# A change to a kernel

A Trainium2 kernel in raw Bass. Each change is traced through the code before it is run; then its result is given, and at the end why.

## The inputs

From the reference program:

~~~python
kernel_name = 'mk_hybrid_d1_jaxref_r8_0af0e0'
~~~

The reference program's inputs, by name, type and shape:

~~~text
L0_attn_a_x: float32 [2, 2048, 128]
L0_attn_a_w_a: float32 [128, 128]
L0_attn_a_w_x: float32 [128, 128]
L0_attn_a_w_out: float32 [128, 64]
L0_attn_a_mat_v_real: float32 [64, 64]
L0_attn_a_mat_v_imag: float32 [64, 64]
L0_attn_a_last_hidden_real: float32 [64]
L0_attn_a_last_hidden_imag: float32 [64]
L0_attn_b_W_qkv: float32 [384, 128]
L0_attn_b_W_out: float32 [128, 128]
L0_ffn_norm_weight: float32 [128]
L0_ffn_router_weight: float32 [16, 128]
L0_ffn_router_bias: float32 [16]
L0_ffn_fc1_weight: float32 [16, 512, 128]
L0_ffn_fc1_bias: float32 [16, 512]
L0_ffn_fc2_weight: float32 [16, 128, 512]
L0_ffn_fc2_bias: float32 [16, 128]
~~~

## The kernel

This version passes the check below. Parts that the changes do not touch are left out, as marked.

~~~python
from contextlib import ExitStack
import concourse.bass as bass
from concourse import mybir
F32 = mybir.dt.float32
BF16 = mybir.dt.bfloat16
F16 = mybir.dt.float16
I32 = mybir.dt.int32
U32 = mybir.dt.uint32
ALU = mybir.AluOpType
ACT = mybir.ActivationFunctionType
AX = mybir.AxisListType
P = 128
EPS = 1e-5
class Count:
    def __init__(self, engine, sem):
        self.engine, self.sem, self.n = engine, sem, 0
    def did(self, instruction):
        instruction.then_inc(self.sem, 1)
        self.n += 1
    def settle(self):
        self.engine.wait_ge(self.sem, self.n)
    def step(self, instruction):
        self.did(instruction)
        self.settle()
def build(nc, x, wa, wx, wo, vr, vi, vrT, viT, h0r, h0i, wqkvT, woutT, nw, rwT, rb, f1T, f1b, f2T, f2b, out):
    NB, LT, D = x.shape
    INNER = vr.shape[0]
    NTOK = NB * LT
    NT = NTOK // P
    TPG = 4
    NG = NT // TPG
    GW = TPG * P
    NK = LT // GW
    LEVELS = LT.bit_length() - 1
    NE = rwT.shape[1]
    NF = f1T.shape[2]
    FT = NF // P
    CAP = NTOK // NE
    TW = D + NE
    AW = D + 1
    NCH = P // NE
    tab = [nc.dram_tensor(f"tab{f}", [NTOK, TW], F32).ap() for f in range(2)]
    acc = [[nc.dram_tensor(f"acc{f}{i}", [NTOK, AW], F32).ap() for i in range(2)] for f in range(2)]
    cntd = [nc.dram_tensor(f"cntd{f}", [P, GW], F32).ap() for f in range(2)]
    with ExitStack() as ctx:
        def sb(name, shape, dt=F32):
            return ctx.enter_context(nc.sbuf_tensor(name, shape, dt))
        def sem(name):
            return ctx.enter_context(nc.semaphore(name))
        ps = ctx.enter_context(nc.psum_tensor("ps", [P, 8, GW], F32))
        xs = sb("xs", [P, NT, D])
        xT = sb("xT", [P, NTOK])
        tb = sb("tb", [P, NT, TW])
        tbf = tb[:, :, :].rearrange("p a b -> p (a b)")
        ident = sb("ident", [P, P])
# ... lines 56 to 60 left out
        waT = sb("waT", [P, 4, INNER])
        VV = sb("VV", [INNER, 4, INNER])
        RT = sb("RT", [P, P])
        Rm = sb("Rm", [P, P])
        XX = sb("XX", [P, 2, P])
        Zm = sb("Zm", [P, P])
        aI = sb("aI", [P, 2, P])
        BD = sb("BD", [P, 3, P])
        nrm = sb("nrm", [P, 4])
        arena = sb("arena", [P, 18440])
        off = [0]
        def carve(n):
            off[0] += n
            return arena[:, off[0] - n:off[0]]
        av = carve(2 * LT).rearrange("p (c t) -> p c t", c=2)
        lev = carve(2 * LT).rearrange("p (c t) -> p c t", c=2)
        SS = carve(2 * LT).rearrange("p (c t) -> p c t", c=2)
        XC = carve(2 * (LT + 1)).rearrange("p (c t) -> p c t", c=2)
        sq = carve(4 * GW).rearrange("p (c t) -> p c t", c=4)
        assert off[0] <= 18440
        mag = tbf[:, 0:2 * GW].rearrange("p (c t) -> p c t", c=2)
        rt2 = tbf[:, 2 * GW:4 * GW].rearrange("p (c t) -> p c t", c=2)
        rec = tbf[:, 4 * GW:5 * GW]
        MB = tbf[:, 3600:3600 + 3 * 2 * D].rearrange("p (i b d) -> p i b d", i=3, b=NB)
# ... lines 85 to 95 left out
        before = sb("before", [P, P], F16)
# ... lines 97 to 110 left out
        L = carve(GW)
# ... lines 112 to 121 left out
        RX = 8
        XE = carve(RX * 2 * TW).rearrange("p (r h w) -> p r h w", r=RX, h=2)
# ... lines 124 to 128 left out
        HD = 8
        NH = D // HD
# ... lines 131 to 135 left out
        KV = carve(3 * GW).rearrange("p (r t) -> p r t", r=3)
        ST = carve(2 * HD * GW).rearrange("p (r i t) -> p r i t", r=2, i=HD)
# ... lines 138 to 140 left out
        WV = carve(HD * P).rearrange("p (i h a) -> p i h a", i=HD, h=NH)
        assert off[0] <= 18440
        RS = tbf[:, HD * GW:(HD + 1) * GW]
        QS = tbf[:, 0:HD * GW].rearrange("p (i t) -> p i t", i=HD)
        wb_in = sem("wb_in")
        ND = 7
        NORMED = (0, NG, NG + ND, 2 * NG + ND)
# ... lines 148 to 167 left out
        NR = 32
        BITS = 10
        NCOUNT = NR + 2
        x_in = [sem(f"x_in{g}") for g in range(NG)]
        wab_in, inv_in, wo_in, h0_in = sem("wab_in"), sem("inv_in"), sem("wo_in"), sem("h0_in")
        stored = sem("stored")
        consts = sem("consts")
        dstep, gstep = sem("dstep"), sem("gstep")
        vp_ready, root_ready = sem("vp_ready"), sem("root_ready")
        normed, transposed, xT_ready = sem("normed"), sem("transposed"), sem("xT_ready")
        nw_start, nw_sq, nw_norm, nw_Y, nw_Z, nw_X, nw_new, nw_newT = (sem(s) for s in ("nw_start", "nw_sq", "nw_norm", "nw_Y", "nw_Z", "nw_X", "nw_new", "nw_newT"))
        bd_ready, mt_prod, mt_ready = sem("bd_ready"), sem("mt_prod"), sem("mt_ready")
        projected, squared, mag_ready, rooted, proj_used = (sem(s) for s in ("projected", "squared", "mag_ready", "rooted", "proj_used"))
        u_ready, u_used, s_ready = sem("u_ready"), sem("u_used"), sem("s_ready")
        lev_ready, raw_ready = sem("lev_ready"), sem("raw_ready")
        ao_ready, x1_ready = sem("ao_ready"), sem("x1_ready")
        N_WIDE, N_LAST = 18, 6
        HALVES = 2 * (N_WIDE + N_LAST)
        AT_FIRST, AT_STEP = 7, 8
        U_CHUNKS = [(0, GW // 2), (GW // 2, GW // 2)] + [(k * GW, GW) for k in range(1, NK)]
        WA, WB = 3.5, 3.5 * 3.5 / 4
        block = ctx.enter_context(nc.Block())
        NSP = 6
        def spread_counts(queue, f, c, done):
            queue.dma_start(csg[c * NE:(c + 1) * NE, :].rearrange("q (e t) -> q e t", e=NE),
                            cntd[f][c * NE:(c + 1) * NE, :].rearrange("e (q t) -> q e t", q=NE)).then_inc(done, 16)
        @block.sync
        def _(sp):
# ... lines 196 to 207 left out
            for i in range(4):
                sp.dma_start(VV[:, i, :], vr if i < 2 else vi).then_inc(wo_in, 16)
            sp.wait_ge(consts, 2)
            for b in range(NB):
                sp.dma_start(MB[64 * b:64 * b + 64, 2, b, :], wo).then_inc(wo_in, 16)
            sp.dma_start(nwc[:, :], nw).then_inc(fb_in, 16)
            sp.dma_start(b1[:, :, :], f1b).then_inc(fb_in, 16)
# ... lines 215 to 217 left out
            sp.dma_start(wou[:, :], woutT).then_inc(wb_in, 16)
            sp.wait_ge(consts, 2)
            for i in range(2):
                sp.dma_start(rwp[:, i, i * NE:(i + 1) * NE], rwT).then_inc(router_in, 16)
# ... lines 222 to 230 left out
            def feed(f):
                sp.wait_ge(x1_ready if f == 0 else x3_ready, NG)
                sp.dma_start(b2[:, :, :], f2b.partition_broadcast(P)).then_inc(b2_in, 16)
                sp.wait_ge(tab_ready, f + 1)
                for q in range(4):
                    t = slice(8 * q, 8 * q + 8)
                    sp.dma_start(tab[f][q * 1024:(q + 1) * 1024, :].rearrange("(t p) w -> p t w", p=P), tb[:, t, :]
                                 ).then_inc(tab_stored, 16)
                sp.wait_ge(cnt_ready, f + 1)
                sp.dma_start(cntd[f][:, :], cnt).then_inc(cnt_stored, 16)
                sp.wait_ge(cnt_stored, 16 * (f + 1))
                for c in range(NSP):
                    spread_counts(sp, f, c, seg_in)
                for i in range(2):
                    sp.wait_ge(scattered[i], 32 * NE // 2 * (f + 1))
                for g in range(NG):
                    for i, to in enumerate((tb[:, g * TPG:(g + 1) * TPG, 0:AW], acc1[:, g * TPG:(g + 1) * TPG, :])):
                        sp.dma_start(to, acc[f][i][g * GW:(g + 1) * GW, :].rearrange("(t p) w -> p t w", p=P)
                                     ).then_inc(acc_in[g], 16)
# ... lines 250 to 258 left out
        def _(pool):
            G = Count(pool, gstep)
# ... lines 261 to 263 left out
            pool.affine_select(out=ident[:, :], in_=ident[:, :], compare_op=ALU.not_equal, fill=1.0, base=0,
                               pattern=[[-1, P]], channel_multiplier=1).then_inc(consts, 1)
            pool.memset(zero, 0.0)
            pool.memset(MB, 0.0)
            pool.memset(rwp[:, :, :], 0.0).then_inc(consts, 1)
            pool.wait_ge(consts, 2)
            G.did(pool.memset(same[:, :], 0.0))
            G.did(pool.memset(ione[:, 0:31], 1))
# ... lines 272 to 287 left out
            for i in range(2):
# ... lines 289 to 291 left out
                last = pool.affine_select(out=half, in_=half, compare_op=ALU.is_ge, fill=0.0, base=HD - 1,
                                          pattern=[[HD, NH]], channel_multiplier=-1)
            last.then_inc(consts, 1)
            pool.wait_ge(proj_used, NK)
            pool.wait_ge(projected, NK)
            lo = 0
            A = av
            for lv in range(1, LEVELS):
                n = LT >> lv
                B = lev[:, :, lo:lo + n]
# ... lines 302 to 310 left out
                A = B
            def feed(f):
                pool.wait_ge(zeroed, 16 * NG * 4)
                pool.wait_ge(normed, NORMED[1 + 2 * f] + 1)
                for g in range(ND, NG):
                    for j in range(g * TPG, (g + 1) * TPG):
                        last = pool.tensor_scalar(tb[:, j, 0:D], xs[:, j, :], s_mean[:, j:j + 1], s_r[:, j:j + 1],
                                                  ALU.subtract, ALU.mult)
                    last.then_inc(normed_pool, 1)
                pool.wait_ge(cnt_stored, 16 * (f + 1))
                for c in range(NSP, NCH):
                    spread_counts(pool, f, c, seg_in_pool)
                pool.wait_ge(tab_stored, 16 * 4 * (f + 1))
                def gather(e):
                    if e == 0:
                        pool.wait_ge(idx_ready, f + 1)
                    if e >= RX:
                        pool.wait_ge(y_ready, f * NE + e - RX + 1)
                    for h in range(2):
                        i = h * NE + e
                        pool.indirect_dma_start(out=XE[:, e % RX, h, :], out_offset=None, in_=tab[f],
                                                in_offset=bass.IndirectOffsetOnAxis(ap=idx[:, i:i + 1], axis=0)
                                                ).then_inc(xe_in[e % RX], 16)
                for e in range(RX - 1):
                    gather(e)
                for e in range(NE):
                    if e + RX - 1 < NE:
                        gather(e + RX - 1)
                    pool.wait_ge(y_ready, f * NE + e + 1)
                    if f * NE + e >= 2:
                        pool.wait_ge(scattered[e % 2], 32 * ((f * NE + e) // 2))
                    for h in range(2):
                        i = h * NE + e
                        pool.indirect_dma_start(out=acc[f][e % 2], out_offset=bass.IndirectOffsetOnAxis(ap=idx[:, i:i + 1], axis=0),
                                                in_=yv[:, e % 2, h, :], in_offset=None, compute_op=ALU.add
                                                ).then_inc(scattered[e % 2], 16)
                for g in range(NG):
                    t = slice(g * TPG, (g + 1) * TPG)
                    pool.wait_ge(acc_in[g], 32 * (f + 1))
                    pool.tensor_tensor(tb[:, t, 0:AW], tb[:, t, 0:AW], acc1[:, t, :], ALU.add).then_inc(acc_sum, 1)
# ... lines 351 to 365 left out
        def _(act):
            act.wait_ge(inv_in, 16 * 8)
            nc.scalar.activation(Zm[:, :], Rm[:, :], ACT.Square, accum_out=nrm[:, 0:1]).then_inc(nw_sq, 1)
            def root(run):
                act.wait_ge(vp_ready, run + 1)
                nc.scalar.activation(s_rt, s_vp, ACT.Sqrt).then_inc(root_ready, 1)
            def keep_xT(run, n, g):
                act.wait_ge(transposed, run * NG + n + 1)
                nc.scalar.activation(xT[:, g * GW:(g + 1) * GW], ps[:, 6 + n % 2, :], ACT.Copy).then_inc(xT_ready, 1)
            done = [0]
            def inverse(upto):
                while done[0] < min(upto, HALVES):
                    i, half = divmod(done[0], 2)
                    if half == 0:
                        act.wait_ge(nw_Y, i + 1)
                        nc.scalar.activation(Zm[:, :], ps[:, 5, 0:P], ACT.Copy).then_inc(nw_Z, 1)
                    else:
                        act.wait_ge(nw_X, i + 1)
                        for a, ready in enumerate((nw_new, nw_newT)):
                            nc.scalar.activation(XX[:, a, :], ps[:, 4, a * P:(a + 1) * P], ACT.Copy,
                                                 scale=WB if i < N_WIDE else 1.0).then_inc(ready, 1)
                    done[0] += 1
            inverse(AT_FIRST - 2)
            root(0)
            def squares(k, at):
                inverse(at + 5)
                act.wait_ge(projected, k + 1)
                if k >= 1:
                    act.wait_ge(mag_ready, k)
                for q in range(4):
                    last = nc.scalar.activation(sq[:, q, :], ps[:, q, :], ACT.Square)
                    if q == 1:
                        inverse(at + 6)
                last.then_inc(squared, 1)
                inverse(at + 7)
                nc.scalar.activation(av[:, :, k * GW:(k + 1) * GW], ps[:, 0:2, :], ACT.Copy)
                nc.scalar.activation(XC[:, :, 1 + k * GW:1 + (k + 1) * GW], ps[:, 2:4, :], ACT.Copy).then_inc(raw_ready, 1)
                inverse(at + 8)
                act.wait_ge(mag_ready, k + 1)
                if k >= 1:
                    act.wait_ge(proj_used, k)
                nc.scalar.activation(rt2, mag, ACT.Sqrt).then_inc(rooted, 1)
            for k in range(NK):
                at = AT_FIRST + AT_STEP * k
                for b in range(NB):
                    inverse(at + b)
                    keep_xT(0, 2 * k + b, b * NK + k)
                squares(k, at)
            inverse(HALVES)
            def feed(f):
                run = 1 + 2 * f
                root(run)
                act.wait_ge(fb_in, 16 * (2 + NCH))
                for n in range(NG):
                    act.wait_ge(transposed, run * NG + n + 1)
                    nc.scalar.activation(xT[:, n * GW:(n + 1) * GW], ps[:, 6 + n % 2, :], ACT.Copy, scale=nwc[:, 0:1]
                                         ).then_inc(xT_ready, 1)
                act.wait_ge(exp_in, f + 1)
                nc.scalar.activation(exs, exs, ACT.Exp).then_inc(exped, 1)
                act.wait_ge(seg_diff, f + 1)
                nc.scalar.activation(cd16.rearrange("p (e t) -> p e t", e=NE)[:, :, 0:31],
                                     ps[:, 3, :].rearrange("p (e t) -> p e t", e=NE)[:, :, 0:31], ACT.Copy).then_inc(cd_ready, 1)
                for e in range(NE):
                    n = f * NE + e
                    act.wait_ge(h_prod, n + 1)
                    if n >= 2:
                        act.wait_ge(y_prod, n - 1)
                    for t in range(FT):
                        last = nc.scalar.activation(hT[:, e % 2, t, :],
                                                    ps[:, 2 * (e % 2) + t // 2, (t % 2) * CAP:(t % 2 + 1) * CAP],
                                                    ACT.Gelu, bias=b1[:, e, t:t + 1])
                    last.then_inc(h_ready, 1)
                for g in range(NG):
                    act.wait_ge(rinv_ready, f * NG + g + 1)
                    for j in range(g * TPG, (g + 1) * TPG):
                        last = nc.scalar.activation(tb[:, j, 0:D], tb[:, j, 0:D], ACT.Copy, scale=rinv[:, j:j + 1])
                    last.then_inc(scaled, 1)
            feed(0)
            root(2)
            def norm(n):
                if n >= 2:
                    act.wait_ge(transposed, 2 * NG + n - 1)
                for t in range(TPG):
                    j = n * TPG + t
                    last = nc.scalar.activation(stage[:, (n % 2) * TPG + t, :], xs[:, j, :], ACT.Identity,
                                                scale=s_r[:, j:j + 1], bias=s_d[:, j:j + 1])
                last.then_inc(normed, 1)
            act.wait_ge(shift_ready, 1)
            norm(0)
            norm(1)
            act.wait_ge(x_ready, NG)
            act.wait_ge(wb_in, 32)
            for i in range(2):
                w = wqkv[:, 2, i::2].rearrange("p (h j) -> p j h", h=NH)
# ... lines 460 to 462 left out
            last.then_inc(wv_ready, 1)
            def exp_min(prod, bank, ex, ready, neg, exped, n):
                act.wait_ge(prod, n + 1)
                if n >= 1:
                    act.wait_ge(ready, n)
                nc.scalar.activation(ex, ps[:, bank, :], ACT.Relu, scale=-1.0).then_inc(neg, 1)
                act.wait_ge(neg, n + 1)
                nc.scalar.activation(ex, ex, ACT.Exp, scale=-1.0).then_inc(exped, 1)
            def spread(n):
                act.wait_ge(rden_ready, n + 1)
                if n >= 2:
                    act.wait_ge(rep_prod, n - 1)
                nc.scalar.activation(rd[:, n % 2, :, :, :],
                                     rden.rearrange("p (t a h) -> p t a h", t=TPG, a=1).to_broadcast([P, TPG, HD, NH]), ACT.Copy
                                     ).then_inc(rd_ready, 1)
            def keep_spread(n):
                act.wait_ge(rep_prod, n + 1)
                if n >= 1:
                    act.wait_ge(on_ready, n)
                nc.scalar.activation(RS, ps[:, 7, :], ACT.Copy).then_inc(rs_ready, 1)
            for n in range(NG):
                act.wait_ge(transposed, 2 * NG + n + 1)
                nc.scalar.activation(xT[:, n * GW:(n + 1) * GW], ps[:, 5, :], ACT.Copy).then_inc(xT_ready, 1)
                exp_min(q_prod, 6, exq, q_ready, q_neg, q_exp, n)
                exp_min(k_prod, 5, exk, k_ready, k_neg, k_exp, n)
# ... lines 488 to 498 left out
        def _(pe):
            pe.wait_ge(consts, 1)
            def transposes(run, n, tiles):
                if run % 2 and n >= ND:
                    pe.wait_ge(normed_pool, (run // 2) * (NG - ND) + n - ND + 1)
                else:
                    pe.wait_ge(normed, NORMED[run] + n + 1)
                if run * NG + n >= 2:
                    pe.wait_ge(xT_ready, run * NG + n - 1)
                for t in range(TPG):
                    last = nc.tensor.transpose(ps[:, 6 + n % 2, t * P:(t + 1) * P], tiles(t), ident[:, :])
                last.then_inc(transposed, 1)
            pe.wait_ge(nw_sq, 1)
            nc.tensor.matmul(ps[:, 5, 0:1], ones[:, :], nrm[:, 0:1], start=True, stop=True).then_inc(nw_norm, 1)
            pe.wait_ge(nw_start, 1)
            done = [0]
            def inverse(upto):
                while done[0] < min(upto, HALVES):
                    i, half = divmod(done[0], 2)
                    if half == 0:
                        nc.tensor.matmul(ps[:, 5, 0:P], ident[:, :], aI[:, 0 if i < N_WIDE else 1, :], start=True, stop=False)
                        pe.wait_ge(nw_new, i + 1)
                        nc.tensor.matmul(ps[:, 5, 0:P], RT[:, :], XX[:, 0, :], start=False, stop=True).then_inc(nw_Y, 1)
                    else:
                        pe.wait_ge(nw_Z, i + 1)
                        pe.wait_ge(nw_newT, i + 1)
                        nc.tensor.matmul(ps[:, 4, 0:P], XX[:, 1, :], Zm[:, :], start=True, stop=True)
                        nc.tensor.matmul(ps[:, 4, P:2 * P], Zm[:, :], XX[:, 1, :], start=True, stop=True).then_inc(nw_X, 1)
                    done[0] += 1
            for k in range(NK):
                at = AT_FIRST + AT_STEP * k
                for b in range(NB):
                    inverse(at + b)
                    if k == 0 and b == 0:
# ... lines 533 to 535 left out
                for b in range(NB):
                    pe.wait_ge(xT_ready, 2 * k + b + 1)
                if k >= 1:
                    pe.wait_ge(raw_ready, k)
# ... lines 540 to 542 left out
                    for b in range(NB):
                        last = nc.tensor.matmul(ps[64 * b:64 * b + 64, q, :], waT[:, q, :],
                                                xT[:, (b * NK + k) * GW:(b * NK + k + 1) * GW], start=True, stop=True)
                last.then_inc(projected, 1)
            pe.wait_ge(wo_in, 16 * (2 + 4))
            pe.wait_ge(xT_ready, NG)
            nc.tensor.matmul(ps[:, 6, 0:D], VV[:, 0:2, :].rearrange("p a b -> p (a b)"), MB[0:64, 2, 0, :], start=True, stop=True)
            nc.tensor.matmul(ps[:, 6, D:2 * D], VV[:, 2:4, :].rearrange("p a b -> p (a b)"), MB[0:64, 2, 0, :],
                             start=True, stop=True).then_inc(mt_prod, 1)
            inverse(HALVES)
            pe.wait_ge(bd_ready, 1)
            pe.wait_ge(h0_in, 16 * 4)
            pe.wait_ge(mt_ready, 1)
            for c, (t0, w) in enumerate(U_CHUNKS):
                bank = 4 + 2 * (c % 2)
                if c >= 2:
# ... lines 559 to 563 left out
                nc.tensor.matmul(ps[:, bank + 1, 0:w], BD[:, 1, :], xr, start=True, stop=False)
                nc.tensor.matmul(ps[:, bank + 1, 0:w], BD[:, 0, :], xi, start=False, stop=True).then_inc(u_ready, 1)
            pe.wait_ge(u_used, len(U_CHUNKS))
            pe.wait_ge(raw_ready, NK)
            def way_out(n, t, i, lhs):
                return nc.tensor.matmul(ps[:, n, t * 2 * D:(t + 1) * 2 * D], lhs, MB[:, i, :, :].rearrange("p b d -> p (b d)"),
                                        start=(i == 2 and t == 0), stop=(i == 1), skip_group_check=True)
# ... lines 571 to 574 left out
            for n in range(2 * NK):
                pe.wait_ge(s_ready, 1 if n < NK else 2)
                for t in range(2):
                    at = (2 * n + t) * P
# ... lines 579 to 581 left out
            def feed(f):
# ... lines 583 to 585 left out
                pe.wait_ge(router_in, 32)
                pe.wait_ge(xT_ready, run * NG + NG)
                for i in range(2):
                    for c in range(4):
# ... lines 590 to 597 left out
                def total(k):
                    if isinstance(k, int) and k == 0:
                        pe.wait_ge(counted, f * NCOUNT + 1)
                    else:
                        pe.wait_ge(cand_ready, k + f * NR)
                    nc.tensor.matmul(ps[:, 2, 0:1], big[:, :], cf[:, 1:2], start=True, stop=False)
                    pe.wait_ge(counted, k + (f * NCOUNT + 1))
                    nc.tensor.matmul(ps[:, 2, 0:1], big[:, :], cf[:, 0:1], start=False, stop=True).then_inc(totalled, 1)
                total(0)
                total(1)
# ... lines 608 to 625 left out
                def turn(e):
                    n = f * NE + e
                    pe.wait_ge(xe_in[e % RX], 32 * (f * NE // RX + e // RX + 1))
                    if n >= 2:
                        pe.wait_ge(xeT_ready, n - 1)
                    for h in range(2):
                        last = nc.tensor.transpose(ps[:, 4 + e % 2, h * P:(h + 1) * P],
                                                   XE[:, e % RX, h, 0:D], ident[:, :])
                    last.then_inc(xe_T, 1)
# ... lines 635 to 660 left out
            def to_xT(m):
                pe.wait_ge(normed, NORMED[2] + m + 1)
                pe.wait_ge(x_ready, NG)
                if m >= 1:
                    pe.wait_ge(k_ready, m)
                for t in range(TPG):
                    last = nc.tensor.transpose(ps[:, 5, t * P:(t + 1) * P], stage[:, (m % 2) * TPG + t, :], ident[:, :])
                last.then_inc(transposed, 1)
            def project_q(m):
                pe.wait_ge(xT_ready, 2 * NG + m + 1)
                if m >= 1:
                    pe.wait_ge(q_ready, m)
                if m >= 2:
                    pe.wait_ge(rden_ready, m - 1)
                nc.tensor.matmul(ps[:, 6, :], wqkv[:, 0, :], xT[:, m * GW:(m + 1) * GW], start=True, stop=True).then_inc(q_prod, 1)
            def project_k(m):
                nc.tensor.matmul(ps[:, 5, :], wqkv[:, 1, :], xT[:, m * GW:(m + 1) * GW], start=True, stop=True).then_inc(k_prod, 1)
            def spread_v(n, i):
                u = n * HD + i
                if u >= 4:
                    pe.wait_ge(v_used, u - 3)
                pe.wait_ge(xT_ready, 2 * NG + n + 1)
                if u == 0:
                    pe.wait_ge(wv_ready, 1)
                nc.tensor.matmul(ps[:, u % 4, :], WV[:, i, :, :].rearrange("p h a -> p (h a)"), xT[:, n * GW:(n + 1) * GW], start=True, stop=True).then_inc(v_prod, 1)
            def numerator(n, i):
                pe.wait_ge(qs_ready, n * HD + 4 * i + 4)
                if i == 0 and n >= 1:
                    pe.wait_ge(on_ready, n)
                for j in range(4):
                    last = nc.tensor.matmul(ps[32 * j:32 * j + 32, 4, :], sel[:, i, :], QS[:, 4 * i + j, :],
                                            start=(i == 0), stop=(i == 1), skip_group_check=True)
                last.then_inc(num_prod, 1)
            def denominator(n):
                pe.wait_ge(qz_ready, n + 1)
                if n + 1 < NG:
                    pe.wait_ge(q_ready, n + 2)
                for t in range(TPG):
                    last = nc.tensor.matmul(ps[:, 6, t * NH:(t + 1) * NH], Zc[:, n % 2, t * P:(t + 1) * P], sel[:, 0, 0:NH],
                                            start=True, stop=True)
                last.then_inc(den_prod, 1)
            def spread_reciprocals(n):
                pe.wait_ge(rd_ready, n + 1)
                if n >= 1:
                    pe.wait_ge(x3_ready, n)
                for t in range(TPG):
                    last = nc.tensor.matmul(ps[:, 7, t * P:(t + 1) * P], rd[:, n % 2, t, :, :].rearrange("p e h -> p (e h)"), ident[:, :], start=True, stop=True)
                last.then_inc(rep_prod, 1)
            def project_out(n):
                pe.wait_ge(on_ready, n + 1)
                for t in range(TPG):
                    last = nc.tensor.matmul(ps[:, 7, t * P:(t + 1) * P], On[:, n % 2, t * P:(t + 1) * P], wou[:, :],
                                            start=True, stop=True)
                last.then_inc(fin_prod, 1)
            pe.wait_ge(consts, 4)
            pe.wait_ge(wb_in, 32)
            to_xT(0)
# ... lines 718 to 737 left out
        def _(dve):
            V = Count(dve, dstep)
            def tt(o, a, b, op):
                return nc.vector.tensor_tensor(o, a, b, op)
            def ts(o, a, s1, s2, op0, op1=None, **kw):
                if op1 is None:
                    return nc.vector.tensor_scalar(o, a, s1, s2, op0, **kw)
                return nc.vector.tensor_scalar(o, a, s1, s2, op0, op1, **kw)
            def stt(o, a, s, b, op0, op1, **kw):
                return nc.vector.scalar_tensor_tensor(o, a, s, b, op0, op1, **kw)
            def stats(g):
                for t in range(TPG):
                    V.did(nc.vector.bn_stats(bst[:, g * TPG + t, :], xs[:, g * TPG + t, :]))
            def scales(run, mul, eps):
                V.settle()
                V.did(tt(s_d, bst[:, :, 1], bst[:, :, 4], ALU.subtract))
# ... lines 754 to 758 left out
                nc.vector.tensor_scalar(s_vp, s_w, mul / P, eps, ALU.mult, ALU.add).then_inc(vp_ready, 1)
                dve.wait_ge(root_ready, run + 1)
                V.step(nc.vector.reciprocal(s_r, s_rt))
                V.step(tt(s_q, s_r, s_r, ALU.mult))
                V.step(tt(s_q, s_q, s_vp, ALU.mult))
                V.step(nc.vector.tensor_scalar(s_q, s_q, -0.5, 1.5, ALU.mult, ALU.add))
                V.step(tt(s_r, s_r, s_q, ALU.mult))
            def normalise(run, n, g, dst):
                for t in range(TPG):
                    j = g * TPG + t
                    last = nc.vector.tensor_scalar(dst(t), xs[:, j, :], s_mean[:, j:j + 1], s_r[:, j:j + 1],
                                                   ALU.subtract, ALU.mult)
                last.then_inc(normed, 1)
            dve.wait_ge(inv_in, 16 * 8)
            dve.wait_ge(nw_sq, 1)
            dve.wait_ge(consts, 1)
            V.did(nc.vector.memset(BD[:, :, :], 0.0))
            V.did(nc.vector.tensor_scalar(Rm[0:64, 64:128], Rm[0:64, 64:128], -1.0, None, ALU.mult))
            V.did(nc.vector.tensor_scalar(RT[0:64, :], RT[0:64, :], -1.0, None, ALU.mult))
            V.did(nc.vector.tensor_scalar(RT[64:128, 64:128], RT[64:128, 64:128], -1.0, None, ALU.mult))
            V.did(nc.vector.tensor_scalar(aI[:, 0, :], ident[:, :], WA / WB, None, ALU.mult))
            V.did(nc.vector.tensor_scalar(aI[:, 1, :], ident[:, :], 2.0, None, ALU.mult))
            dve.wait_ge(nw_norm, 1)
            V.step(nc.vector.tensor_scalar(nrm[:, 1:2], ps[:, 5, 0:1], 0.5, None, ALU.mult))
            V.step(nc.vector.reciprocal(nrm[:, 2:3], nrm[:, 1:2]))
            nc.vector.tensor_scalar(nrm[:, 3:4], nrm[:, 2:3], -1.0, None, ALU.mult).then_inc(nw_start, 1)
            dve.wait_ge(nw_start, 1)
            nc.vector.tensor_scalar(XX[:, 0, :], RT[:, :], nrm[:, 3:4], None, ALU.mult).then_inc(nw_new, 1)
            nc.vector.tensor_scalar(XX[:, 1, :], Rm[:, :], nrm[:, 2:3], None, ALU.mult).then_inc(nw_newT, 1)
            order = [b * NK + k for k in range(NK) for b in range(NB)]
            for g in order:
# ... lines 790 to 792 left out
            def norm_a(k):
                for b in range(NB):
                    n = 2 * k + b
                    if n >= 2:
                        dve.wait_ge(transposed, n - 1)
                    normalise(0, n, b * NK + k, lambda t: stage[:, b * TPG + t, :])
            def coefficients(k):
                dve.wait_ge(squared, k + 1)
                if k >= 1:
                    dve.wait_ge(rooted, k)
                nc.vector.tensor_tensor(mag, sq[:, 0:4:2, :], sq[:, 1:4:2, :], ALU.add).then_inc(mag_ready, 1)
                dve.wait_ge(mag_ready, k + 1)
                V.step(nc.vector.tensor_scalar(rec, mag[:, 0, :], 1.0, None, ALU.add))
                V.step(nc.vector.reciprocal(rec, rec))
                dve.wait_ge(rooted, k + 1)
                dve.wait_ge(raw_ready, k + 1)
                X = XC[:, :, 1 + k * GW:1 + (k + 1) * GW]
                V.did(tt(X, X, rt2[:, 1:2, :].to_broadcast([P, 2, GW]), ALU.mult))
                V.step(tt(rec, rec, rt2[:, 0, :], ALU.mult))
                A = av[:, :, k * GW:(k + 1) * GW]
                tt(A, A, rec.rearrange("p (a t) -> p a t", a=1).to_broadcast([P, 2, GW]), ALU.mult).then_inc(proj_used, 1)
            norm_a(0)
            for k in range(NK):
                if k + 1 < NK:
                    norm_a(k + 1)
                coefficients(k)
            dve.wait_ge(mt_prod, 1)
            for b, r in enumerate((slice(0, 64), slice(64, 128))):
                V.did(nc.vector.tensor_copy(MB[r, 0, b, :], ps[r, 6, 0:D]))
                last = nc.vector.tensor_scalar(MB[r, 1, b, :], ps[r, 6, D:2 * D], -1.0, None, ALU.mult)
            last.then_inc(mt_ready, 1)
            dve.wait_ge(nw_newT, N_WIDE + N_LAST + 1)
            lo_, hi_ = slice(0, 64), slice(64, 128)
            V.did(nc.vector.tensor_copy(BD[lo_, 0, lo_], XX[lo_, 1, lo_]))
            V.did(nc.vector.tensor_copy(BD[hi_, 0, hi_], XX[hi_, 1, hi_]))
            V.did(nc.vector.tensor_copy(BD[lo_, 1, lo_], XX[lo_, 1, hi_]))
            V.did(nc.vector.tensor_scalar(BD[hi_, 1, hi_], XX[hi_, 1, lo_], -1.0, None, ALU.mult))
            V.did(nc.vector.tensor_scalar(BD[lo_, 2, lo_], XX[lo_, 1, hi_], -1.0, None, ALU.mult))
            nc.vector.tensor_copy(BD[hi_, 2, hi_], XX[hi_, 1, lo_]).then_inc(bd_ready, 1)
            def times(cr, ci, n, q, o, add_to, done=None, count=0):
                t1, t2 = T1[:, :, 0:n], T2[:, :, 0:n]
                V.did(tt(t1, cr.to_broadcast([P, 2, n]), q, ALU.mult))
                V.step(tt(t2, ci.to_broadcast([P, 2, n]), q, ALU.mult))
                to = t1 if add_to else o
                if add_to:
# ... lines 838 to 841 left out
                    else:
                        tt(o, o, t1, ALU.add).then_inc(done, 1)
                        dve.wait_ge(done, count)
                else:
                    V.did(tt(to[:, 0, :], t1[:, 0, :], t2[:, 1, :], ALU.subtract))
                    V.step(tt(to[:, 1, :], t1[:, 1, :], t2[:, 0, :], ALU.add))
            for c, (t0, w) in enumerate(U_CHUNKS):
                H = w // 2
# ... lines 850 to 852 left out
                U = ps[:, 4 + 2 * (c % 2):6 + 2 * (c % 2), 0:w]
                times(av[:, 0:1, e], av[:, 1:2, e], H, U[:, :, 0::2], SS[:, :, e], False)
                v = mag[:, :, 0:H]
                tt(v, SS[:, :, e], U[:, :, 1::2], ALU.add).then_inc(u_used, 1)
                dve.wait_ge(u_used, c + 1)
                times(av[:, 0:1, o], av[:, 1:2, o], H, v, SS[:, :, o], False)
# ... lines 859 to 861 left out
            for lv in range(1, LEVELS):
                s, n = 1 << lv, LT >> (lv + 1)
                dve.wait_ge(lev_ready, 2 * lv)
                A = lev[:, :, lv_at[lv]:lv_at[lv] + 2 * n]
# ... lines 866 to 870 left out
            for lv in range(LEVELS - 2, -1, -1):
                s, n = 1 << lv, (LT >> (lv + 1)) - 1
                A = lev[:, :, lv_at[lv]:lv_at[lv] + 2 * (n + 1)] if lv else av
# ... lines 874 to 886 left out
            def feed(f):
# ... lines 888 to 897 left out
                def over(v):
                    return v.rearrange("p (t e) -> p t e", e=1).to_broadcast([P, NT, NE])
# ... lines 900 to 922 left out
                def bit(r):
                    ts(junk, L, cand.bitcast(F32), None, ALU.is_ge, ALU.add, accum_out=cf[:, 0:1]).then_inc(counted, 1)
                    stt(hit, cand, nb[:, bass.ds(r, 1)], bits[:, bass.ds(r + 1, 1)], ALU.bitwise_xor, ALU.bitwise_or
                        ).then_inc(both_ready, 1)
                    stt(miss, cand, pb[:, bass.ds(r, 1)], bits[:, bass.ds(r + 1, 1)], ALU.bitwise_xor, ALU.bitwise_or
                        ).then_inc(both_ready, 1)
                    dve.wait_ge(both_ready, r * 2 + (f * 2 * (NR - 1) + 2))
                    dve.wait_ge(totalled, r + (base + 2))
                    ts(cand.bitcast(F32), ps[:, 2, 0:1], miss.bitcast(F32), hit.bitcast(F32), ALU.max, ALU.min).then_inc(cand_ready, 1)
                    dve.wait_ge(cand_ready, r + (f * NR + 2))
# ... lines 933 to 944 left out
                T = thr.bitcast(F32)
# ... lines 946 to 977 left out
                def keep_xe(e):
                    n = f * NE + e
                    dve.wait_ge(xe_T, n + 1)
                    if n >= 2:
                        dve.wait_ge(h_prod, n - 1)
                    ts(xeT[:, e % 2, :], ps[:, 4 + e % 2, 0:CAP], nwc[:, 0:1], None, ALU.mult
                       ).then_inc(xeT_ready, 1)
# ... lines 985 to 999 left out
                def sum_rows(g):
                    t = slice(g * TPG, (g + 1) * TPG)
                    dve.wait_ge(acc_sum, f * NG + g + 1)
                    gs = tb[:, t, D:AW].rearrange("p t a -> p (t a)")
                    V.step(stt(rinv[:, t], gs, 0.0, gs, ALU.is_equal, ALU.add))
                    nc.vector.reciprocal(rinv[:, t], rinv[:, t]).then_inc(rinv_ready, 1)
# ... lines 1006 to 1019 left out
            def take_q(n):
                dve.wait_ge(q_exp, n + 1)
                if n >= 2:
                    dve.wait_ge(qs_ready, HD * (n - 1))
                stt(qn[:, n % 2, :], ps[:, 6, :], 0.0, exq, ALU.max, ALU.add).then_inc(q_ready, 1)
            def take_k(n):
                r = n % 2
                dve.wait_ge(k_exp, n + 1)
                stt(kn[:, r, :], ps[:, 5, :], 0.0, exk, ALU.max, ALU.add).then_inc(k_ready, 1)
                dve.wait_ge(k_ready, n + 1)
                if n % NK:
                    dve.wait_ge(z_ready, n)
                nc.vector.tensor_tensor_scan(Zs[:, r, :], kn[:, r, :], kn[:, r, :], Zs[:, 1 - r, GW - 1:GW] if n % NK else 0.0,
                                             ALU.add, ALU.max).then_inc(z_ready, 1)
            def times_k(u):
                dve.wait_ge(v_prod, u + 1)
                if u >= 3:
                    dve.wait_ge(state_ready, u - 2)
                tt(KV[:, u % 3, :], ps[:, u % 4, :], kn[:, u // HD % 2, :], ALU.mult).then_inc(v_used, 1)
            def running_sum(u):
                n, i = divmod(u, HD)
                r = n % 2
                dve.wait_ge(v_used, u + 1)
                if n >= 2:
                    dve.wait_ge(qs_ready, u - 2 * HD + 1)
                if n % NK:
                    dve.wait_ge(state_ready, u - HD + 1)
                nc.vector.tensor_tensor_scan(ST[:, r, i, :], ones[:, 0:1].to_broadcast([P, GW]), KV[:, u % 3, :], ST[:, 1 - r, i, GW - 1:GW] if n % NK else 0.0,
                                             ALU.mult, ALU.add).then_inc(state_ready, 1)
            def take_den(n):
                dve.wait_ge(den_prod, n + 1)
                if n >= 1:
                    dve.wait_ge(rd_ready, n)
                V.step(ts(rden, ps[:, 6, 0:TPG * NH], 1e-6 * HD ** 0.5, None, ALU.max))
                nc.vector.reciprocal(rden, rden).then_inc(rden_ready, 1)
            def divide(n):
                dve.wait_ge(num_prod, 2 * (n + 1))
                dve.wait_ge(rs_ready, n + 1)
                if n >= 2:
                    dve.wait_ge(fin_prod, n - 1)
                tt(On[:, n % 2, :], ps[:, 4, :], RS, ALU.mult).then_inc(on_ready, 1)
            def add_out(n):
                dve.wait_ge(fin_prod, n + 1)
                row = xs[:, n * TPG:(n + 1) * TPG, :].rearrange("p t d -> p (t d)")
                tt(row, row, ps[:, 7, :], ALU.add).then_inc(x3_ready, 1)
                dve.wait_ge(x3_ready, n + 1)
                stats(n)
# ... lines 1067 to 1089 left out
def kernel(**inputs):
# ... lines 1091 to 1095 left out
    E, F, _ = i["ffn_fc1_weight"].shape
# ... lines 1097 to 1115 left out
    args = {k: nc.dram_tensor(f"in_{k}", v.shape, mybir.dt.from_np(v.dtype), kind="ExternalInput").ap() for k, v in arrays.items()}
    args["out"] = nc.dram_tensor("out_0", arrays["x"].shape, F32, kind="ExternalOutput").ap()
# ... lines 1118 to 1121 left out
~~~

## The check

Each version is built for the chip and then run in the instruction-level simulator with its race detector on. The run must end, and the outputs must be finite and agree with the reference within bounds. A version can fail by a data race, a semaphore race, a deadlock, NaN or inf, wrong values, a read of memory that it has not written, or a refusal by the build. The simulator fills memory that was never written with NaN and refuses most reads of bytes that still belong to an earlier tile.

## Change 1, to the kernel above

~~~diff
--- before.py
+++ after.py
@@ -64,7 +64,6 @@
         Rm = sb("Rm", [P, P])
         XX = sb("XX", [P, 2, P])
         Zm = sb("Zm", [P, P])
-        aI = sb("aI", [P, 2, P])
         BD = sb("BD", [P, 3, P])
         nrm = sb("nrm", [P, 4])
         arena = sb("arena", [P, 18440])
@@ -75,6 +74,8 @@
         av = carve(2 * LT).rearrange("p (c t) -> p c t", c=2)
         lev = carve(2 * LT).rearrange("p (c t) -> p c t", c=2)
         SS = carve(2 * LT).rearrange("p (c t) -> p c t", c=2)
+        cI = SS[:, 0, 0:10 * P].rearrange("p (i d) -> p i d", i=10)
+        PX = SS[:, 1, 0:2 * P].rearrange("p (i d) -> p i d", i=2)
         XC = carve(2 * (LT + 1)).rearrange("p (c t) -> p c t", c=2)
         sq = carve(4 * GW).rearrange("p (c t) -> p c t", c=4)
         assert off[0] <= 18440
@@ -175,17 +176,20 @@
         dstep, gstep = sem("dstep"), sem("gstep")
         vp_ready, root_ready = sem("vp_ready"), sem("root_ready")
         normed, transposed, xT_ready = sem("normed"), sem("transposed"), sem("xT_ready")
-        nw_start, nw_sq, nw_norm, nw_Y, nw_Z, nw_X, nw_new, nw_newT = (sem(s) for s in ("nw_start", "nw_sq", "nw_norm", "nw_Y", "nw_Z", "nw_X", "nw_new", "nw_newT"))
+        nw_start, nw_sq, nw_norm, nw_Y, nw_Z, nw_mid, nw_PX, nw_X, nw_XT, nw_new, nw_newT = (
+            sem(s) for s in ("nw_start", "nw_sq", "nw_norm", "nw_Y", "nw_Z", "nw_mid", "nw_PX", "nw_X", "nw_XT", "nw_new", "nw_newT"))
         bd_ready, mt_prod, mt_ready = sem("bd_ready"), sem("mt_prod"), sem("mt_ready")
         projected, squared, mag_ready, rooted, proj_used = (sem(s) for s in ("projected", "squared", "mag_ready", "rooted", "proj_used"))
         u_ready, u_used, s_ready = sem("u_ready"), sem("u_used"), sem("s_ready")
         lev_ready, raw_ready = sem("lev_ready"), sem("raw_ready")
         ao_ready, x1_ready = sem("ao_ready"), sem("x1_ready")
-        N_WIDE, N_LAST = 18, 6
-        HALVES = 2 * (N_WIDE + N_LAST)
-        AT_FIRST, AT_STEP = 7, 8
+        PAIRS = (3.9,) * 8 + (3.4, 2.2)
+        SLOPES = (3.9, 3.4, 2.2)
+        N_PAIR, N_LAST = len(PAIRS), 2
+        UNITS = [(i, part) for i in range(N_PAIR) for part in ("form", "square", "apply")]
+        UNITS += [(i, part) for i in range(N_PAIR, N_PAIR + N_LAST) for part in ("form", "apply")]
+        AT_FIRST, AT_STEP = 9, 7
         U_CHUNKS = [(0, GW // 2), (GW // 2, GW // 2)] + [(k * GW, GW) for k in range(1, NK)]
-        WA, WB = 3.5, 3.5 * 3.5 / 4
         block = ctx.enter_context(nc.Block())
         NSP = 6
         def spread_counts(queue, f, c, done):
@@ -371,36 +375,41 @@
                 nc.scalar.activation(s_rt, s_vp, ACT.Sqrt).then_inc(root_ready, 1)
             def keep_xT(run, n, g):
                 act.wait_ge(transposed, run * NG + n + 1)
-                nc.scalar.activation(xT[:, g * GW:(g + 1) * GW], ps[:, 6 + n % 2, :], ACT.Copy).then_inc(xT_ready, 1)
+                nc.scalar.activation(xT[:, g * GW:(g + 1) * GW], ps[:, 7, :], ACT.Copy).then_inc(xT_ready, 1)
             done = [0]
             def inverse(upto):
-                while done[0] < min(upto, HALVES):
-                    i, half = divmod(done[0], 2)
-                    if half == 0:
+                while done[0] < min(upto, len(UNITS)):
+                    i, part = UNITS[done[0]]
+                    if part == "form":
                         act.wait_ge(nw_Y, i + 1)
-                        nc.scalar.activation(Zm[:, :], ps[:, 5, 0:P], ACT.Copy).then_inc(nw_Z, 1)
+                        nc.scalar.activation(Zm[:, :], ps[:, 6, 0:P], ACT.Copy,
+                                             scale=PAIRS[i] ** 2 / 4 if i < N_PAIR else 1.0).then_inc(nw_Z, 1)
+                    elif part == "square":
+                        act.wait_ge(nw_mid, i + 1)
+                        nc.scalar.activation(PX[:, :, :], ps[:, 4, 0:2 * P].rearrange("p (a d) -> p a d", a=2), ACT.Copy
+                                             ).then_inc(nw_PX, 1)
                     else:
                         act.wait_ge(nw_X, i + 1)
-                        for a, ready in enumerate((nw_new, nw_newT)):
-                            nc.scalar.activation(XX[:, a, :], ps[:, 4, a * P:(a + 1) * P], ACT.Copy,
-                                                 scale=WB if i < N_WIDE else 1.0).then_inc(ready, 1)
+                        nc.scalar.activation(XX[:, 0, :], ps[:, 5, 0:P], ACT.Copy).then_inc(nw_new, 1)
+                        act.wait_ge(nw_XT, i + 1)
+                        nc.scalar.activation(XX[:, 1, :], ps[:, 4, 0:P], ACT.Copy).then_inc(nw_newT, 1)
                     done[0] += 1
             inverse(AT_FIRST - 2)
             root(0)
             def squares(k, at):
-                inverse(at + 5)
+                inverse(at + 4)
                 act.wait_ge(projected, k + 1)
                 if k >= 1:
                     act.wait_ge(mag_ready, k)
                 for q in range(4):
                     last = nc.scalar.activation(sq[:, q, :], ps[:, q, :], ACT.Square)
                     if q == 1:
-                        inverse(at + 6)
+                        inverse(at + 5)
                 last.then_inc(squared, 1)
-                inverse(at + 7)
+                inverse(at + 6)
                 nc.scalar.activation(av[:, :, k * GW:(k + 1) * GW], ps[:, 0:2, :], ACT.Copy)
                 nc.scalar.activation(XC[:, :, 1 + k * GW:1 + (k + 1) * GW], ps[:, 2:4, :], ACT.Copy).then_inc(raw_ready, 1)
-                inverse(at + 8)
+                inverse(at + 7)
                 act.wait_ge(mag_ready, k + 1)
                 if k >= 1:
                     act.wait_ge(proj_used, k)
@@ -411,7 +420,7 @@
                     inverse(at + b)
                     keep_xT(0, 2 * k + b, b * NK + k)
                 squares(k, at)
-            inverse(HALVES)
+            inverse(len(UNITS))
             def feed(f):
                 run = 1 + 2 * f
                 root(run)
@@ -503,27 +512,44 @@
                     pe.wait_ge(normed_pool, (run // 2) * (NG - ND) + n - ND + 1)
                 else:
                     pe.wait_ge(normed, NORMED[run] + n + 1)
-                if run * NG + n >= 2:
-                    pe.wait_ge(xT_ready, run * NG + n - 1)
+                bank = 6 + n % 2 if run else 7
+                if run * NG + n >= (2 if run else 1):
+                    pe.wait_ge(xT_ready, run * NG + n - (1 if run else 0))
                 for t in range(TPG):
-                    last = nc.tensor.transpose(ps[:, 6 + n % 2, t * P:(t + 1) * P], tiles(t), ident[:, :])
+                    last = nc.tensor.transpose(ps[:, bank, t * P:(t + 1) * P], tiles(t), ident[:, :])
                 last.then_inc(transposed, 1)
             pe.wait_ge(nw_sq, 1)
             nc.tensor.matmul(ps[:, 5, 0:1], ones[:, :], nrm[:, 0:1], start=True, stop=True).then_inc(nw_norm, 1)
             pe.wait_ge(nw_start, 1)
             done = [0]
             def inverse(upto):
-                while done[0] < min(upto, HALVES):
-                    i, half = divmod(done[0], 2)
-                    if half == 0:
-                        nc.tensor.matmul(ps[:, 5, 0:P], ident[:, :], aI[:, 0 if i < N_WIDE else 1, :], start=True, stop=False)
+                while done[0] < min(upto, len(UNITS)):
+                    i, part = UNITS[done[0]]
+                    pair = i < N_PAIR
+                    c = SLOPES.index(PAIRS[i]) if pair else 0
+                    if part == "form":
+                        nc.tensor.matmul(ps[:, 6, 0:P], ident[:, :], cI[:, c if pair else 9, :], start=True, stop=False)
                         pe.wait_ge(nw_new, i + 1)
-                        nc.tensor.matmul(ps[:, 5, 0:P], RT[:, :], XX[:, 0, :], start=False, stop=True).then_inc(nw_Y, 1)
+                        nc.tensor.matmul(ps[:, 6, 0:P], RT[:, :], XX[:, 0, :], start=False, stop=True).then_inc(nw_Y, 1)
+                    elif part == "square":
+                        pe.wait_ge(nw_newT, i + 1)
+                        nc.tensor.matmul(ps[:, 4, 0:P], ident[:, :], cI[:, 3 + c, :], start=True, stop=False, skip_group_check=True)
+                        nc.tensor.matmul(ps[:, 4, P:2 * P], cI[:, 6 + c, :], XX[:, 1, :], start=False, stop=False,
+                                         skip_group_check=True)
+                        pe.wait_ge(nw_Z, i + 1)
+                        nc.tensor.matmul(ps[:, 4, 0:P], Zm[:, :], Zm[:, :], start=False, stop=False, skip_group_check=True)
+                        nc.tensor.matmul(ps[:, 4, P:2 * P], Zm[:, :], XX[:, 1, :], start=False, stop=True,
+                                         skip_group_check=True).then_inc(nw_mid, 1)
                     else:
-                        pe.wait_ge(nw_Z, i + 1)
-                        pe.wait_ge(nw_newT, i + 1)
-                        nc.tensor.matmul(ps[:, 4, 0:P], XX[:, 1, :], Zm[:, :], start=True, stop=True)
-                        nc.tensor.matmul(ps[:, 4, P:2 * P], Zm[:, :], XX[:, 1, :], start=True, stop=True).then_inc(nw_X, 1)
+                        if pair:
+                            pe.wait_ge(nw_PX, i + 1)
+                            step, xt = PX[:, 0, :], PX[:, 1, :]
+                        else:
+                            pe.wait_ge(nw_Z, i + 1)
+                            pe.wait_ge(nw_newT, i + 1)
+                            step, xt = Zm[:, :], XX[:, 1, :]
+                        nc.tensor.matmul(ps[:, 5, 0:P], xt, step, start=True, stop=True).then_inc(nw_X, 1)
+                        nc.tensor.matmul(ps[:, 4, 0:P], step, xt, start=True, stop=True).then_inc(nw_XT, 1)
                     done[0] += 1
             for k in range(NK):
                 at = AT_FIRST + AT_STEP * k
@@ -546,10 +572,10 @@
                 last.then_inc(projected, 1)
             pe.wait_ge(wo_in, 16 * (2 + 4))
             pe.wait_ge(xT_ready, NG)
-            nc.tensor.matmul(ps[:, 6, 0:D], VV[:, 0:2, :].rearrange("p a b -> p (a b)"), MB[0:64, 2, 0, :], start=True, stop=True)
-            nc.tensor.matmul(ps[:, 6, D:2 * D], VV[:, 2:4, :].rearrange("p a b -> p (a b)"), MB[0:64, 2, 0, :],
+            nc.tensor.matmul(ps[:, 7, 0:D], VV[:, 0:2, :].rearrange("p a b -> p (a b)"), MB[0:64, 2, 0, :], start=True, stop=True)
+            nc.tensor.matmul(ps[:, 7, D:2 * D], VV[:, 2:4, :].rearrange("p a b -> p (a b)"), MB[0:64, 2, 0, :],
                              start=True, stop=True).then_inc(mt_prod, 1)
-            inverse(HALVES)
+            inverse(len(UNITS))
             pe.wait_ge(bd_ready, 1)
             pe.wait_ge(h0_in, 16 * 4)
             pe.wait_ge(mt_ready, 1)
@@ -769,15 +795,17 @@
                     last = nc.vector.tensor_scalar(dst(t), xs[:, j, :], s_mean[:, j:j + 1], s_r[:, j:j + 1],
                                                    ALU.subtract, ALU.mult)
                 last.then_inc(normed, 1)
+            dve.wait_ge(consts, 1)
+            V.did(nc.vector.memset(BD[:, :, :], 0.0))
+            for i, a in enumerate(SLOPES):
+                for j, value in enumerate((2 / a, a - a * a / 4, a / 2)):
+                    V.did(nc.vector.tensor_scalar(cI[:, 3 * j + i, :], ident[:, :], value, None, ALU.mult))
+            V.did(nc.vector.tensor_scalar(cI[:, 9, :], ident[:, :], 2.0, None, ALU.mult))
             dve.wait_ge(inv_in, 16 * 8)
             dve.wait_ge(nw_sq, 1)
-            dve.wait_ge(consts, 1)
-            V.did(nc.vector.memset(BD[:, :, :], 0.0))
             V.did(nc.vector.tensor_scalar(Rm[0:64, 64:128], Rm[0:64, 64:128], -1.0, None, ALU.mult))
             V.did(nc.vector.tensor_scalar(RT[0:64, :], RT[0:64, :], -1.0, None, ALU.mult))
             V.did(nc.vector.tensor_scalar(RT[64:128, 64:128], RT[64:128, 64:128], -1.0, None, ALU.mult))
-            V.did(nc.vector.tensor_scalar(aI[:, 0, :], ident[:, :], WA / WB, None, ALU.mult))
-            V.did(nc.vector.tensor_scalar(aI[:, 1, :], ident[:, :], 2.0, None, ALU.mult))
             dve.wait_ge(nw_norm, 1)
             V.step(nc.vector.tensor_scalar(nrm[:, 1:2], ps[:, 5, 0:1], 0.5, None, ALU.mult))
             V.step(nc.vector.reciprocal(nrm[:, 2:3], nrm[:, 1:2]))
@@ -818,10 +846,10 @@
                 coefficients(k)
             dve.wait_ge(mt_prod, 1)
             for b, r in enumerate((slice(0, 64), slice(64, 128))):
-                V.did(nc.vector.tensor_copy(MB[r, 0, b, :], ps[r, 6, 0:D]))
-                last = nc.vector.tensor_scalar(MB[r, 1, b, :], ps[r, 6, D:2 * D], -1.0, None, ALU.mult)
+                V.did(nc.vector.tensor_copy(MB[r, 0, b, :], ps[r, 7, 0:D]))
+                last = nc.vector.tensor_scalar(MB[r, 1, b, :], ps[r, 7, D:2 * D], -1.0, None, ALU.mult)
             last.then_inc(mt_ready, 1)
-            dve.wait_ge(nw_newT, N_WIDE + N_LAST + 1)
+            dve.wait_ge(nw_newT, N_PAIR + N_LAST + 1)
             lo_, hi_ = slice(0, 64), slice(64, 128)
             V.did(nc.vector.tensor_copy(BD[lo_, 0, lo_], XX[lo_, 1, lo_]))
             V.did(nc.vector.tensor_copy(BD[hi_, 0, hi_], XX[hi_, 1, hi_]))
~~~

### Trace

1. The diff in order.
- `aI` goes. `cI` (10×128 columns) and `PX` (2×128) become views of `SS`.
- Semaphores `nw_mid`, `nw_PX` and `nw_XT` are added.
- `HALVES` becomes `UNITS`; `AT_FIRST, AT_STEP` become 9, 7.
- ACT: `keep_xT` reads bank 7; `inverse` has form, square and apply; the offsets in `squares` drop by one.
- PE: run 0 transposes use bank 7 only; `inverse` uses banks 6 (form), 4 (square, transposed apply) and 5 (apply).
- The `mt_prod` product moves to bank 7.
- DVE: the `cI` writes come before `inv_in`; the final wait is `N_PAIR + N_LAST + 1`.

2. Sizes. `tb` is stored in four 1024-row pieces, so NTOK=4096, NT=32, NG=8, GW=512. The two batch halves (`64 * b`) give NB=2, LT=2048, NK=4. `SS` has 2048 columns per half; `cI` takes 1280 of half 0 and `PX` 256 of half 1. Both fit, and SBUF use falls.

3. Does the algebra hold? Old form: c·I − AX, with `XX[:, 0]` as X and `XX[:, 1]` as its transpose. For a pair with slope a, form gives 2/a − x, scaled by a²/4: Z = a/2 − a²x/4. Square puts `cI[3+c]` = a − a²/4 plus ZᵀZ into columns 0:P, which is a − (a²/4)(ax − a²x²/4), the factor of a second step. Columns P:2P get (a/2 + Z)Xᵀ = (a − a²x/4)Xᵀ, the first step transposed. Apply forms `xt`ᵀ·`step` and `step`ᵀ·`xt`: the new X and its transpose. The index `3 * j + i` matches `c`, `3 + c`, `6 + c`; index 9 is 2.0 for the last two steps, where the ACT scale is 1.0.

4. Does it converge with only two last steps? `nrm` starts the spectrum within (0, 1], by the doubled embedding. Sixteen steps at 3.9 multiply small values by about 2.9e9 and leave grown ones in [0.0975, 1]. Two at 3.4 give [0.304, 1], then [0.51, 1]. Two at 2.2 give [0.807, 1], then [0.987, 1]. Two Newton steps bring 0.013 to 1.7e-4 to 3e-8. Total gain is about 6.4e11, against 3.5^18·64 = 4e11 before. Rounding drift is corrected by the last steps, and in a pair both X and its transpose come from one `PX`.

5. Are `cI` bytes written before PE reads them? The nine products and the 2.0 one follow `dve.wait_ge(consts, 1)`, which covers `ident`. Each is `V.did`; the later `V.step` calls wait for the whole `dstep` count before the `nw_start` instruction issues, and PE has `pe.wait_ge(nw_start, 1)`. Closed.

6. Bank 4 accumulation. The first square matmul has start=True on columns 0:P. The Trainium skill's PSUM page says that clears the written bits of the whole 2 KiB bank over the written quadrants. Thus the start=False write to P:2P finds clear bits and overwrites; Z·Z then adds on 0:P and Z·Xᵀ adds on P:2P. The two groups use disjoint columns with one first flag, the idiom that page permits. Columns 0:P never see stop=True, but the page says that flag has no observable effect, and all four calls carry `skip_group_check=True`.

7. PSUM reuse, trip i.
- Bank 6: form i overwrites what ACT read in form i−1; PE waited `nw_Z` ≥ i in square or apply i−1.
- Bank 4: square waits `nw_newT` ≥ i+1, which covers ACT's transposed read of trip i−1 (the count starts at 1 from DVE). Apply waits `nw_PX` ≥ i+1 before overwriting; a last trip waits `nw_newT` instead.
- Bank 5: form i waited `nw_new` ≥ i+1, so ACT's read of trip i−1 is over. DVE's read of the norm precedes `nw_start`.
While ACT reads bank 5 after `nw_X`, PE writes bank 4; while ACT reads bank 6, PE's constant matmul writes bank 4. No shared bank.

8. SBUF reuse. `Zm` is rewritten after ACT waited `nw_mid` or, in last trips, `nw_XT`, which follow its readers. `PX` is rewritten after `nw_XT` of the previous trip. `XX[:, 0]` is written after `nw_X`, its reader being the form whose `nw_Y` ACT awaited. `XX[:, 1]` is written after `nw_XT`, and its pair readers ended by `nw_mid`. Closed.

9. Bank 7 and transposes. Run 0, n=1: PE waits `xT_ready` ≥ 1; n=7: ≥ 7. Each earlier copy is out of bank 7. Run 1, n=0 uses bank 6 and waits 7; n=1 uses bank 7 and waits 8. `mt_prod` on bank 7 waits `xT_ready` ≥ NG, and `mt_ready` precedes the U chunks. Closed.

10. Can the interleaving deadlock? There are 34 units. ACT unit u needs PE unit u; PE unit u needs ACT units up to u−1: form needs the previous apply, square the form, apply the square. At k=0 PE does 9 units and transposes n=0; ACT does 7, then `root(0)`, then 9, then keeps n=0. PE's transposes n=1 need `xT_ready` 1, reached after ACT's unit 8. At k=1, at=16: ACT does `inverse(20)` before waiting `projected`. Lines 540 to 542, which may hold PE's calls, are left out. If they reach at+5, PE's last unit needs ACT's at+4 units, which ACT does first; so the lowered ACT offset still suffices. At k=3, at=30, at+4 = 34 finishes the list. `raw_ready` waits sit behind ACT units PE has already issued. Closed for what is printed.

11. Does another user of `SS` collide? DVE writes it after `u_ready`, behind all PE readers of `cI` and `PX` in TensorE's program-order completion. ACT's `PX` writes precede those readers. Pool's tree waits `proj_used` ≥ 4, which needs `rooted` 4, which ACT issues after `inverse(37)`; so all units are finished by then. The definitions of `zero` and `stage` are left out; nothing printed settles them.

12. New semaphores each have one producer: PE for `nw_mid` and `nw_XT`, ACT for `nw_PX`. `nw_newT` ends at 1 + 12 = 13, the new DVE wait. Removed `aI`, `HALVES`, `WA`, `WB` have no printed use left.

13. Weighing. No printed line fails. The riskiest access is the second start in bank 4 after ACT's `PX` read, closed by `pe.wait_ge(nw_PX, i + 1)`. Residual risk lies in hidden arena aliases and rounding. The forecast is a pass.

Verdict before the run: it passes the check (chance of passing: 84 in 100).

### Result

The version passed the check. It also gave the right result on a Trainium2 chip.

## Why change 1 passed

A near version failed with a data race:

~~~text
PsumBankConflict: PSUM bank conflict (core 0): Activation READ(ps) and the earlier PE WRITE(ps) both use PSUM bank 5, partitions 0-31, and nothing orders them: the earlier instruction is PE instruction #10 and engine Activation is only synchronized with PE instructions through #8.
Prior Instruction I-1781 :  PE Matmult out=[dt.float32@ps_set+2560:[[4096, 128], [1, 128]]] in=[dt.float32@arena_set+8192:[[18440, 128], [1, 128]], dt.float32@ident_set:[[128, 128], [1, 128]]] start_tensor_calc=True stop_tensor_calc=False tile_size=(128, 128) tile_position=(0, 0) 
[cut]
~~~

From that version to this one (the hunks that bear on the fault; 2 others are left out):

~~~diff
--- before.py
+++ after.py
@@ -376,5 +376,5 @@
             def keep_xT(run, n, g):
                 act.wait_ge(transposed, run * NG + n + 1)
-                nc.scalar.activation(xT[:, g * GW:(g + 1) * GW], ps[:, 6 + n % 2, :], ACT.Copy).then_inc(xT_ready, 1)
+                nc.scalar.activation(xT[:, g * GW:(g + 1) * GW], ps[:, 7, :], ACT.Copy).then_inc(xT_ready, 1)
             done = [0]
             def inverse(upto):
@@ -383,5 +383,5 @@
                     if part == "form":
                         act.wait_ge(nw_Y, i + 1)
-                        nc.scalar.activation(Zm[:, :], ps[:, 5, 0:P], ACT.Copy,
+                        nc.scalar.activation(Zm[:, :], ps[:, 6, 0:P], ACT.Copy,
                                              scale=PAIRS[i] ** 2 / 4 if i < N_PAIR else 1.0).then_inc(nw_Z, 1)
                     elif part == "square":
@@ -391,7 +391,7 @@
                     else:
                         act.wait_ge(nw_X, i + 1)
-                        nc.scalar.activation(XX[:, 0, :], ps[:, 5, P:2 * P], ACT.Copy).then_inc(nw_new, 1)
+                        nc.scalar.activation(XX[:, 0, :], ps[:, 5, 0:P], ACT.Copy).then_inc(nw_new, 1)
                         act.wait_ge(nw_XT, i + 1)
-                        nc.scalar.activation(XX[:, 1, :], ps[:, 5, 2 * P:3 * P], ACT.Copy).then_inc(nw_newT, 1)
+                        nc.scalar.activation(XX[:, 1, :], ps[:, 4, 0:P], ACT.Copy).then_inc(nw_newT, 1)
                     done[0] += 1
             inverse(AT_FIRST - 2)
@@ -513,8 +513,9 @@
                 else:
                     pe.wait_ge(normed, NORMED[run] + n + 1)
-                if run * NG + n >= 2:
-                    pe.wait_ge(xT_ready, run * NG + n - 1)
+                bank = 6 + n % 2 if run else 7
+                if run * NG + n >= (2 if run else 1):
+                    pe.wait_ge(xT_ready, run * NG + n - (1 if run else 0))
                 for t in range(TPG):
-                    last = nc.tensor.transpose(ps[:, 6 + n % 2, t * P:(t + 1) * P], tiles(t), ident[:, :])
+                    last = nc.tensor.transpose(ps[:, bank, t * P:(t + 1) * P], tiles(t), ident[:, :])
                 last.then_inc(transposed, 1)
             pe.wait_ge(nw_sq, 1)
@@ -528,10 +529,10 @@
                     c = SLOPES.index(PAIRS[i]) if pair else 0
                     if part == "form":
-                        nc.tensor.matmul(ps[:, 5, 0:P], ident[:, :], cI[:, c if pair else 9, :], start=True, stop=False)
+                        nc.tensor.matmul(ps[:, 6, 0:P], ident[:, :], cI[:, c if pair else 9, :], start=True, stop=False)
                         pe.wait_ge(nw_new, i + 1)
-                        nc.tensor.matmul(ps[:, 5, 0:P], RT[:, :], XX[:, 0, :], start=False, stop=True).then_inc(nw_Y, 1)
+                        nc.tensor.matmul(ps[:, 6, 0:P], RT[:, :], XX[:, 0, :], start=False, stop=True).then_inc(nw_Y, 1)
                     elif part == "square":
+                        pe.wait_ge(nw_newT, i + 1)
                         nc.tensor.matmul(ps[:, 4, 0:P], ident[:, :], cI[:, 3 + c, :], start=True, stop=False, skip_group_check=True)
-                        pe.wait_ge(nw_newT, i + 1)
                         nc.tensor.matmul(ps[:, 4, P:2 * P], cI[:, 6 + c, :], XX[:, 1, :], start=False, stop=False,
                                          skip_group_check=True)
@@ -548,6 +549,6 @@
                             pe.wait_ge(nw_newT, i + 1)
                             step, xt = Zm[:, :], XX[:, 1, :]
-                        nc.tensor.matmul(ps[:, 5, P:2 * P], xt, step, start=True, stop=True).then_inc(nw_X, 1)
-                        nc.tensor.matmul(ps[:, 5, 2 * P:3 * P], step, xt, start=True, stop=True).then_inc(nw_XT, 1)
+                        nc.tensor.matmul(ps[:, 5, 0:P], xt, step, start=True, stop=True).then_inc(nw_X, 1)
+                        nc.tensor.matmul(ps[:, 4, 0:P], step, xt, start=True, stop=True).then_inc(nw_XT, 1)
                     done[0] += 1
             for k in range(NK):
~~~

The easiest place to break is the form unit's first matmul: `ident` times `cI` is issued before `pe.wait_ge(nw_new, i + 1)`, so PE writes early while Activation may still be copying the previous apply's result.

In the near version that matmul wrote bank 5, and Activation read the apply result from `ps[:, 5, P:2 * P]`. The message names it: PE #10, output offset 2560 = 5 × 512, operand at arena 8192, the start of `SS` and so `cI` slot 0. Counting PE instructions (norm 1, form 2 and 3, square 4 to 7, apply 8 and 9) makes #8 the `nw_X` matmul, so the reader is likely the `nw_new` copy. Separate columns did not help: the Trainium skill's PSUM page counts by bank and quadrant, and the message reports bank 5.

Here the form writes `ps[:, 6, 0:P]`, the apply result is in bank 5 and its transpose in bank 4. Bank 6's last Activation read is covered by `nw_Z`. Bank 4 is safe because `pe.wait_ge(nw_newT, i + 1)` now stands before the square's start matmul. Run 0's transposes keep to bank 7, out of the form's bank.

The trace in hindsight. The forecast was right. Step 7 decided it: it gave each bank its reader and the wait that frees it, including the moved `nw_newT` wait. It did not mention that the early form matmul may write bank 6 while Activation reads bank 5, the same overlap in time as in the near run, where both used bank 5; its bank assignments still cover it. Step 13 ranked bank 4 after the `PX` read as riskiest, another place than the one that failed nearby.



Step 10 rested partly on left-out PE lines for the interleaving, and step 11 on left-out lines around `zero`, `stage` and the U chunks. The pass settles those doubts for the simulator; the reported correct chip result is separate evidence.

To carry over. When a PE matmul is hoisted above its wait, check that its whole PSUM bank, not only its columns, is free of the other engine's pending read, and that each reused bank's wait stands before the first matmul into it.
